# Pool work interleaved with the edge-row gathers of the attention phase

A Trainium2 kernel in raw Bass, reviewed for correctness before it was run.

## The reference

~~~python
import numpy as np
import jax
import jax.numpy as jnp
def _softmax(x, axis=-1):
    return jax.nn.softmax(x, axis=axis)
def _gelu(x):
    return jax.nn.gelu(x, approximate=True)
def _silu(x):
    return jax.nn.silu(x)
def _sigmoid(x):
    return jax.nn.sigmoid(x)
def _layernorm(x, axis=-1, eps=1e-05):
    m = jnp.mean(x, axis=axis, keepdims=True)
    v = jnp.var(x, axis=axis, keepdims=True)
    return (x - m) / jnp.sqrt(v + eps)
def _scatter_add(tgt, idx, src, axis=0):
    return tgt.at[idx].add(src)
def _segment_sum(src, seg, n):
    return jax.ops.segment_sum(src, seg, n)
kernel_name = 'mk_gps_d1_gnn_r8_ccc980'
def setup_inputs(seed: int=0):
    np.random.seed(seed)
    _w = jnp.asarray
    def _rec_inputs():
        import jax
        import jax.numpy as jnp
        _gk = jax.random.key(seed)
        x = -0.0003713 + 1 * jax.random.normal(jax.random.fold_in(_gk, 1), (6250, 256), jnp.float32)
        src = jax.random.randint(jax.random.fold_in(_gk, 2), (200000,), 0, 6250, jnp.int32)
        dst = jnp.minimum((6250 * jax.random.uniform(jax.random.fold_in(_gk, 3), (200000,)) ** 2.0).astype(jnp.int32), 49999)
        _o = jnp.argsort(dst, stable=True)
        src = src[_o]
        dst = dst[_o]
        return (x, src, dst)
    x, src, dst = _rec_inputs()
    def _L0_gnn_setup():
        import jax, jax.numpy as jnp
        import numpy as np
        N_NODES = 6250
        N_EDGES = 100000
        IN_DIM = 256
        N_HEADS = 4
        HEAD_DIM = 64
        NEG_SLOPE = 0.2
        def _gat_conv(x, edge_index, W, att_src, att_dst):
            n = x.shape[0]
            loops = jnp.arange(n, dtype=edge_index.dtype)
            src = jnp.concatenate([edge_index[0], loops])
            dst = jnp.concatenate([edge_index[1], loops])
            xp = (x @ W).reshape(n, N_HEADS, HEAD_DIM)
            a_src = jnp.einsum('nhc,hc->nh', xp, att_src)
            a_dst = jnp.einsum('nhc,hc->nh', xp, att_dst)
            e = jax.nn.leaky_relu(a_src[src] + a_dst[dst], NEG_SLOPE)
            e_max = jax.ops.segment_max(e, dst, num_segments=n)
            e_exp = jnp.exp(e - e_max[dst])
            denom = jax.ops.segment_sum(e_exp, dst, num_segments=n)
            alpha = e_exp / denom[dst]
            out = jax.ops.segment_sum(alpha[:, :, None] * xp[src], dst, num_segments=n)
            return out.reshape(n, N_HEADS * HEAD_DIM)
        key = jax.random.key(seed)
        k1, k2, k3, k4, k5 = jax.random.split(key, 5)
        x = jax.random.normal(k1, (N_NODES, IN_DIM), dtype=jnp.float32)
        edge_index = jax.random.randint(k2, (2, N_EDGES), 0, N_NODES, dtype=jnp.int64)
        w_scale = (2.0 / (IN_DIM + N_HEADS * HEAD_DIM)) ** 0.5
        W = jax.random.normal(k3, (IN_DIM, N_HEADS * HEAD_DIM), dtype=jnp.float32) * w_scale
        a_scale = (2.0 / (1 + HEAD_DIM)) ** 0.5
        att_src = jax.random.normal(k4, (N_HEADS, HEAD_DIM), dtype=jnp.float32) * a_scale
        att_dst = jax.random.normal(k5, (N_HEADS, HEAD_DIM), dtype=jnp.float32) * a_scale
        return {'x': x, 'edge_index': edge_index, 'W': W, 'att_src': att_src, 'att_dst': att_dst}
    _L0_gnn_all = _L0_gnn_setup()
    _L0_gnn_in = {k: v for k, v in _L0_gnn_all.items() if k in ('W', 'att_src', 'att_dst')}
    del _L0_gnn_all
    def _L0_mix_setup():
        import math
        import jax, jax.numpy as jnp
        import numpy as np
        EPS_DIV = 1e-07
        EPS_NORM = 1e-12
        def _l2_normalize(x, axis):
            n = jnp.sqrt(jnp.sum(x * x, axis=axis, keepdims=True))
            return x / jnp.maximum(n, EPS_NORM)
        key = jax.random.key(seed)
        ks = jax.random.split(key, 5)
        b, N, C = (8, 512, 256)
        x = jax.random.normal(ks[0], (b, N, C), dtype=jnp.float32)
        W_qkv = jax.random.normal(ks[1], (C, 3 * C), dtype=jnp.float32) * (1.0 / math.sqrt(C))
        b_qkv = jax.random.normal(ks[2], (3 * C,), dtype=jnp.float32) * 0.02
        W_out = jax.random.normal(ks[3], (C, C), dtype=jnp.float32) * (1.0 / math.sqrt(C))
        b_out = jax.random.normal(ks[4], (C,), dtype=jnp.float32) * 0.02
        return {'x': x, 'W_qkv': W_qkv, 'b_qkv': b_qkv, 'W_out': W_out, 'b_out': b_out}
    _L0_mix_all = _L0_mix_setup()
    _L0_mix_in = {k: v for k, v in _L0_mix_all.items() if k in ('W_qkv', 'b_qkv', 'W_out', 'b_out')}
    del _L0_mix_all
    def _L0_ffn_setup():
        import jax, jax.numpy as jnp
        import numpy as np
        BN_EPS = 0.001
        def _bn(h, g, b, m, v):
            return g * (h - m) * jax.lax.rsqrt(v + BN_EPS) + b
        key = jax.random.key(seed)
        ks = jax.random.split(key, 8)
        B, F, Df = (256, 64, 256)
        E, H, D = (8, 256, 256)
        s1 = 1.0 / np.sqrt(Df)
        s2 = 1.0 / np.sqrt(H)
        return {'x': jax.random.normal(ks[0], (B, F, Df), jnp.float32), 'Wr': jax.random.normal(ks[1], (Df, E), jnp.float32) * s1, 'br': jnp.zeros((E,), jnp.float32), 'W1': jax.random.normal(ks[2], (E, Df, H), jnp.float32) * s1, 'b1': jnp.zeros((E, H), jnp.float32), 'g1': jnp.ones((E, H), jnp.float32), 'be1': jnp.zeros((E, H), jnp.float32), 'm1': jnp.zeros((E, H), jnp.float32), 'v1': jnp.ones((E, H), jnp.float32), 'W2': jax.random.normal(ks[3], (E, H, H), jnp.float32) * s2, 'b2': jnp.zeros((E, H), jnp.float32), 'g2': jnp.ones((E, H), jnp.float32), 'be2': jnp.zeros((E, H), jnp.float32), 'm2': jnp.zeros((E, H), jnp.float32), 'v2': jnp.ones((E, H), jnp.float32), 'Wo': jax.random.normal(ks[4], (E, H, D), jnp.float32) * s2, 'bo': jnp.zeros((E, D), jnp.float32)}
    _L0_ffn_all = _L0_ffn_setup()
    _L0_ffn_in = {k: v for k, v in _L0_ffn_all.items() if k in ('Wr', 'br', 'W1', 'b1', 'g1', 'be1', 'm1', 'v1', 'W2', 'b2', 'g2', 'be2', 'm2', 'v2', 'Wo', 'bo')}
    del _L0_ffn_all
    return {'x': x, 'src': src, 'dst': dst, 'L0_gnn_W': _L0_gnn_in['W'], 'L0_gnn_att_src': _L0_gnn_in['att_src'], 'L0_gnn_att_dst': _L0_gnn_in['att_dst'], 'L0_mix_W_qkv': _L0_mix_in['W_qkv'], 'L0_mix_b_qkv': _L0_mix_in['b_qkv'], 'L0_mix_W_out': _L0_mix_in['W_out'], 'L0_mix_b_out': _L0_mix_in['b_out'], 'L0_ffn_Wr': _L0_ffn_in['Wr'], 'L0_ffn_br': _L0_ffn_in['br'], 'L0_ffn_W1': _L0_ffn_in['W1'], 'L0_ffn_b1': _L0_ffn_in['b1'], 'L0_ffn_g1': _L0_ffn_in['g1'], 'L0_ffn_be1': _L0_ffn_in['be1'], 'L0_ffn_m1': _L0_ffn_in['m1'], 'L0_ffn_v1': _L0_ffn_in['v1'], 'L0_ffn_W2': _L0_ffn_in['W2'], 'L0_ffn_b2': _L0_ffn_in['b2'], 'L0_ffn_g2': _L0_ffn_in['g2'], 'L0_ffn_be2': _L0_ffn_in['be2'], 'L0_ffn_m2': _L0_ffn_in['m2'], 'L0_ffn_v2': _L0_ffn_in['v2'], 'L0_ffn_Wo': _L0_ffn_in['Wo'], 'L0_ffn_bo': _L0_ffn_in['bo']}
def reference(x, src, dst, L0_gnn_W, L0_gnn_att_src, L0_gnn_att_dst, L0_mix_W_qkv, L0_mix_b_qkv, L0_mix_W_out, L0_mix_b_out, L0_ffn_Wr, L0_ffn_br, L0_ffn_W1, L0_ffn_b1, L0_ffn_g1, L0_ffn_be1, L0_ffn_m1, L0_ffn_v1, L0_ffn_W2, L0_ffn_b2, L0_ffn_g2, L0_ffn_be2, L0_ffn_m2, L0_ffn_v2, L0_ffn_Wo, L0_ffn_bo):
    import jax
    import jax.numpy as jnp
    def _L0_gnn_ref(x, edge_index, W, att_src, att_dst):
        import jax, jax.numpy as jnp
        import numpy as np
        N_NODES = 6250
        N_EDGES = 100000
        IN_DIM = 256
        N_HEADS = 4
        HEAD_DIM = 64
        NEG_SLOPE = 0.2
        def _gat_conv(x, edge_index, W, att_src, att_dst):
            n = x.shape[0]
            loops = jnp.arange(n, dtype=edge_index.dtype)
            src = jnp.concatenate([edge_index[0], loops])
            dst = jnp.concatenate([edge_index[1], loops])
            xp = (x @ W).reshape(n, N_HEADS, HEAD_DIM)
            a_src = jnp.einsum('nhc,hc->nh', xp, att_src)
            a_dst = jnp.einsum('nhc,hc->nh', xp, att_dst)
            e = jax.nn.leaky_relu(a_src[src] + a_dst[dst], NEG_SLOPE)
            e_max = jax.ops.segment_max(e, dst, num_segments=n)
            e_exp = jnp.exp(e - e_max[dst])
            denom = jax.ops.segment_sum(e_exp, dst, num_segments=n)
            alpha = e_exp / denom[dst]
            out = jax.ops.segment_sum(alpha[:, :, None] * xp[src], dst, num_segments=n)
            return out.reshape(n, N_HEADS * HEAD_DIM)
        y = _gat_conv(x, edge_index, W, att_src, att_dst)
        return jax.nn.relu(y)
    def _L0_mix_ref(x, W_qkv, b_qkv, W_out, b_out):
        import math
        import jax, jax.numpy as jnp
        import numpy as np
        EPS_DIV = 1e-07
        EPS_NORM = 1e-12
        def _l2_normalize(x, axis):
            n = jnp.sqrt(jnp.sum(x * x, axis=axis, keepdims=True))
            return x / jnp.maximum(n, EPS_NORM)
        b, N, C = x.shape
        qkv = x @ W_qkv + b_qkv
        q, k, v = jnp.split(qkv, 3, axis=2)
        q = q - jnp.mean(q, axis=2, keepdims=True)
        k = k - jnp.mean(k, axis=2, keepdims=True)
        q2 = q * q
        k2 = k * k
        q2s = jnp.sum(q2, axis=2, keepdims=True)
        k2s = jnp.sum(k2, axis=2, keepdims=True)
        k2 = _l2_normalize(k2 / (k2s + EPS_DIV), axis=-2)
        q2 = _l2_normalize(q2 / (q2s + EPS_DIV), axis=-1)
        kv = jnp.einsum('bnc,bnd->bcd', k2, v)
        t2 = jnp.einsum('bnc,bcd->bnd', q2, kv) / math.sqrt(N)
        attn = v + t2
        return attn @ W_out + b_out
    def _L0_ffn_ref(x, Wr, br, W1, b1, g1, be1, m1, v1, W2, b2, g2, be2, m2, v2, Wo, bo):
        import jax, jax.numpy as jnp
        import numpy as np
        BN_EPS = 0.001
        def _bn(h, g, b, m, v):
            return g * (h - m) * jax.lax.rsqrt(v + BN_EPS) + b
        feat = jnp.mean(x, axis=0)
        w = jax.nn.softmax(feat @ Wr + br, axis=-1)
        h = jnp.einsum('bfd,edh->bfeh', x, W1) + b1
        h = jax.nn.relu(_bn(h, g1, be1, m1, v1))
        h = jnp.einsum('bfeh,ehk->bfek', h, W2) + b2
        h = jax.nn.relu(_bn(h, g2, be2, m2, v2))
        y = jnp.einsum('bfeh,ehd->bfed', h, Wo) + bo
        return jnp.einsum('bfed,fe->bfd', y, w)
    edge_index = jnp.stack([src, dst])
    xn = _layernorm(x, axis=-1)
    x = x + _L0_gnn_ref(xn, edge_index, L0_gnn_W, L0_gnn_att_src, L0_gnn_att_dst) + _L0_mix_ref(xn[None], L0_mix_W_qkv, L0_mix_b_qkv, L0_mix_W_out, L0_mix_b_out)[0]
    x = x + _L0_ffn_ref(_layernorm(x, axis=-1)[None], L0_ffn_Wr, L0_ffn_br, L0_ffn_W1, L0_ffn_b1, L0_ffn_g1, L0_ffn_be1, L0_ffn_m1, L0_ffn_v1, L0_ffn_W2, L0_ffn_b2, L0_ffn_g2, L0_ffn_be2, L0_ffn_m2, L0_ffn_v2, L0_ffn_Wo, L0_ffn_bo)[0]
    return x
_drawn_inputs = setup_inputs
def setup_inputs(seed=0):
    import zlib
    import numpy as np
    out = dict(_drawn_inputs(seed))
    spreads = {'L0_ffn_br': (0.0, 0.318),
     'L0_ffn_b1': (0.0, 0.449),
     'L0_ffn_g1': (1.0, 0.2),
     'L0_ffn_be1': (0.0, 0.455),
     'L0_ffn_m1': (0.0, 0.442),
     'L0_ffn_v1': (1.0, 0.6),
     'L0_ffn_b2': (0.0, 0.32),
     'L0_ffn_g2': (1.0, 0.2),
     'L0_ffn_be2': (0.0, 0.336),
     'L0_ffn_m2': (0.0, 0.332),
     'L0_ffn_v2': (1.0, 0.6),
     'L0_ffn_bo': (0.0, 0.1)}
    factors = {'L0_mix_b_out': 4.111}
    for name, (base, spread) in spreads.items():
        noise = np.random.default_rng([zlib.crc32(name.encode()), seed]).standard_normal(out[name].shape)
        drawn = base * np.exp(spread * noise) if base else spread * noise
        out[name] = jnp.asarray(drawn.astype(out[name].dtype))
    for name, factor in factors.items():
        out[name] = (out[name] * factor).astype(out[name].dtype)
    return out
~~~

## The kernel before

This version passed the check below.

Parts that the change does not touch are left out, as marked.

~~~python
from contextlib import ExitStack
import numpy as np
import concourse.bass as bass
from concourse import mybir
ALU = mybir.AluOpType
ACT = mybir.ActivationFunctionType
AX = mybir.AxisListType.X
F32 = mybir.dt.float32
BF16 = mybir.dt.bfloat16
I32 = mybir.dt.int32
P = 128
N, D = 6250, 256
HEADS, HD = 4, 64
NB = -(-N // P)
NPAD = NB * P
EDGES = 200000
CH = 4
GE = CH * P
NG = -(-EDGES // GE)
NX = NB - 1
SV = 8
NS = -(-(NG + NX) // SV)
NVT = 448
TT = NVT * CH // P
LROWS = NVT + 1
NODST = 7000
BIG = 1.0e34
HC = HD + 1
RW = HEADS * HC
TW = RW + HEADS
MW = 2 * D + 2
E, LN_EPS, BN_EPS, DIV_EPS, NORM_EPS = 8, 1e-5, 1e-3, 1e-7, 1e-12
IB = 7
NI = NB // IB
IN_ = IB * P
HN = IN_ // 2
SLOPE = 0.2
ONE = 1
C_ID, C_IOTA, C_VALID, C_GLAST, C_THR, C_W = 0, P, 2 * P, 2 * P + NB, 2 * P + NB + 1, 2 * P + NB + 2
# ... lines 40 to 53 left out
class Mem:
# ... lines 55 to 57 left out
    def sb(self, name, shape, dt=F32):
        return self.ctx.enter_context(self.nc.sbuf_tensor(name, shape, dt))
    def ps(self, name, shape, dt=F32):
        return self.ctx.enter_context(self.nc.psum_tensor(name, shape, dt))
    def sem(self, name):
        Mem.sems.append(self.nc.alloc_semaphore(name=name))
# ... lines 64 to 67 left out
    def start_counts(self, ahead=()):
        with self.nc.Block() as block:
            @block.gpsimd
            def _(pool):
                for c in self.counts:
                    pool.sem_inc(c, ONE)
                for c, n in ahead:
                    pool.sem_inc(c, n)
    @staticmethod
    def clear(nc):
# ... lines 78 to 97 left out
def edge_lists(nc, io, dr, K, W):
    with ExitStack() as ctx:
# ... lines 100 to 127 left out
        with nc.Block() as block:
# ... lines 129 to 149 left out
            @block.gpsimd
            def _(pool):
                pool.wait_ge(idx_ready, ONE + 1)
                for k, name in enumerate(("src", "dst")):
                    pool.indirect_dma_start(xrows[:, k, :], None, io[name],
                                            bass.IndirectOffsetOnAxis(ap=gidx[:, 0:1], axis=0)).then_inc(gathered, 16)
            @block.tensor
# ... lines 157 to 314 left out
def project(nc, io, dr, K):
    with ExitStack() as ctx:
# ... lines 317 to 358 left out
        with nc.Block() as block:
# ... lines 360 to 379 left out
                        load(q, i * (2 * IN_) + (q + 2) * IN_)
                        store(1 - q, i, q + 1)
                sp.wait_ge(xn_d, ONE + (NI - 2) * IB)
                load(0, (NI - 1) * IN_)
                store(1, 0, NI - 2)
                store(0, 0, NI - 1)
                sp.wait_ge(pad_stored, 16 * len(pads))
                for s in (xnt_stored, rows_stored):
                    for q in range(2):
                        sp.wait_ge(s[q], 16 + 16 * ((NI + 1 - q) // 2))
            @block.gpsimd
            def _(pool):
                pool.memset(k_acc[:], 0.0).then_inc(added, 1)
                pool.memset(kk_acc[:], 0.0).then_inc(added, 1)
                def back(q, t, u, ahead):
                    pool.wait_ge(kn_d, ONE + t(IB) + IB)
                    pool.wait_ge(added, ONE + t(2) + 2)
                    pool.tensor_tensor(k_acc[:], k_acc[:], k7[:], ALU.add).then_inc(added, 1)
                    pool.wait_ge(kk_d, ONE + t(IB) + IB)
                    pool.tensor_tensor(kk_acc[:], kk_acc[:], kk7[:], ALU.add).then_inc(added, 1)
                pipeline(pool, lambda q, t, u: None, back)
            @block.tensor
            def _(pe):
                pe.wait_ge(set_, ONE + 4)
                pe.matmul(ps_a[:, :], zeros[:, 0:P], zeros[:, :], start=True, stop=False, skip_group_check=True)
                def front(q, t, u):
                    for j in range(IB):
                        pe.wait_ge(xn_d, ONE + t(IB) + (j + 1))
                        pe.wait_ge(xnt_d, ONE + t(IB) + max(j - 1, 0))
                        for kh in range(2):
                            mm = pe.transpose(ps_t[j % 2][:, kh * P:(kh + 1) * P], xn7[q][:, j, kh * P:(kh + 1) * P],
                                              K.cst[:, C_ID:C_ID + P])
                        mm.then_inc(turned, 1)
                def back(q, t, u, ahead):
                    for j in range(IB):
                        pe.wait_ge(xnt_d, ONE + t(IB) + (j + 1))
                        pe.wait_ge(kb_d, ONE + t(IB) + max(j - 1, 0))
                        for kh in range(2):
                            mm = pe.matmul(ps_k[j % 2][:, 0:D], xnt7[q][:, j, kh, :], K.wk[:, kh, :],
                                           start=(kh == 0), stop=(kh == 1))
                        mm.then_inc(k_d, 1)
                        pe.wait_ge(rows_d, ONE + t(IB) + max(j - 1, 0))
                        for kh in range(2):
                            mm = pe.matmul(ps_p[j % 2][:, 0:D + 2 * HEADS], xnt7[q][:, j, kh, :], K.wcat[:, kh, :],
                                           start=(kh == 0), stop=(kh == 1))
                        mm.then_inc(proj_d, 1)
                    for j in range(IB):
                        pe.wait_ge(kn_d, ONE + t(IB) + (j + 1))
                        for kh in range(2):
                            mm = pe.matmul(ps_a[:, kh * D:(kh + 1) * D], xn7[q][:, j, kh * P:(kh + 1) * P], k7[:, j, :],
                                           start=False, stop=False, skip_group_check=True)
                        mm.then_inc(sums_d, 1)
                    if ahead:
                        front(*ahead)
                pipeline(pe, front, back)
                pe.wait_ge(col_d, ONE + 2)
                for k in range(2):
                    for kh in range(2):
                        pe.matmul(ps_s[:, 2 * k + kh:2 * k + kh + 1], col[:, k, kh * P:(kh + 1) * P], ones[:, 0:1],
                                  start=True, stop=True).then_inc(col_mm, 1)
                pe.wait_ge(fin, ONE + 2)
                for mh in range(2):
                    for kh in range(2):
                        pe.matmul(ps_p[mh][:, 0:D], att[:, kh, mh * P:(mh + 1) * P], K.wvo[:, kh, :],
                                  start=(kh == 0), stop=(kh == 1)).then_inc(end_mm, 1)
            @block.scalar
            def _(act):
                def front(q, t, u):
                    act.wait_ge(var_d, ONE + t(1) + 1)
                    act.activation(var[:, 1, :], var[:, 0, :], ACT.Sqrt).then_inc(std_d, 1)
                def back(q, t, u, ahead):
                    for j in range(IB):
                        act.wait_ge(kb_d, ONE + t(IB) + (j + 1))
                        act.activation(k7[:, j, :], k7[:, j, :], ACT.Square, accum_out=ks7[:, 0, j:j + 1]).then_inc(k2_d, 1)
                        if j == 0:
                            act.wait_ge(rows_stored[q], u(16) + 16)
                            act.wait_ge(init_d, ONE + t(2))
                        act.wait_ge(proj_d, ONE + t(IB) + (j + 1))
                        act.copy(rows7[q][:, j, 0:RW].rearrange("p (h c) -> p h c", c=HC)[:, :, 0:HD],
                                 ps_p[j % 2][:, 0:D].rearrange("p (h c) -> p h c", c=HD))
                        act.copy(rows7[q][:, j, RW:RW + 2 * HEADS], ps_p[j % 2][:, D:D + 2 * HEADS]).then_inc(rows_d, 1)
                    act.wait_ge(rows_d, ONE + t(IB) + IB)
                    act.dma_start(dr["table"][bass.ds(t(IN_), IN_), :].rearrange("(j p) c -> p j c", p=P),
                                  rows7[q][:, :, 0:TW]).then_inc(rows_stored[q], 16)
                    act.wait_ge(added, ONE + t(2) + 2)
                    for j in range(IB):
                        act.wait_ge(kn_d, ONE + t(IB) + (j + 1))
                        act.activation(kk7[:, j, :], k7[:, j, :], ACT.Square).then_inc(kk_d, 1)
                        if j == 0 and ahead:
                            front(*ahead)
                pipeline(act, front, back)
                act.wait_ge(fin, ONE + 2)
                act.activation(ssb[:, 4:6], ssb[:, 2:4], ACT.Sqrt).then_inc(end_sq, 1)
            @block.vector
            def _(dve):
                dve.memset(ones[:], 1.0).then_inc(set_, 1)
                dve.memset(zeros[:], 0.0).then_inc(set_, 1)
                for q in range(2):
                    dve.memset(rows7[q][:], 1.0).then_inc(set_, 1)
                def stat(j, q, t, u):
                    if j == 0:
                        dve.wait_ge(x_in[q], u(16) + 16)
                    dve.bn_stats(stats[:, j, :], x7[q][:, j, :]).then_inc(stats_d, 1)
                def variance(q, t, u):
                    dve.wait_ge(stats_d, ONE + t(IB) + IB)
                    settle(dve, settled)
                    for j in range(IB):
                        dve.bn_aggr(mv[:, j, :], stats[:, j, :]).then_inc(aggr_d, 1)
                    dve.wait_ge(aggr_d, ONE + t(IB) + IB)
                    dve.tensor_scalar(var[:, 0, :].unsqueeze(2), mv[:, :, 1:2], LN_EPS, None, ALU.add).then_inc(var_d, 1)
                def norm(q, t, u):
                    dve.wait_ge(std_d, ONE + t(1) + 1)
                    dve.reciprocal(var[:, 1, :], var[:, 1, :]).then_inc(rstd_d, 1)
                    dve.wait_ge(rstd_d, ONE + t(1) + 1)
                    for j in range(IB):
                        dve.tensor_scalar(xn7[q][:, j, :], x7[q][:, j, :], mv[:, j, 0:1], var[:, 1, j:j + 1],
                                          ALU.subtract, ALU.mult).then_inc(xn_d, 1)
                def turn(q, t, u):
                    dve.wait_ge(xnt_stored[q], u(16) + 16)
                    for j in range(IB):
                        dve.wait_ge(turned, ONE + t(IB) + (j + 1))
                        dve.tensor_copy(xnt7[q][:, j, :, :].rearrange("p k n -> p (k n)"), ps_t[j % 2][:, 0:2 * P]).then_inc(xnt_d, 1)
                def front(q, t, u):
                    for j in range(IB):
                        stat(j, q, t, u)
                    variance(q, t, u)
                    norm(q, t, u)
                    turn(q, t, u)
                def back(q, t, u, ahead):
                    dve.wait_ge(sums_d, ONE + t(IB))
                    dve.wait_ge(kk_d, ONE + t(IB))
                    dve.wait_ge(added, ONE + t(2) + 1)
                    for j in range(IB):
                        dve.wait_ge(k_d, ONE + t(IB) + (j + 1))
                        dve.tensor_tensor(k7[:, j, :], ps_k[j % 2][:, 0:D], K.bk[:], ALU.add).then_inc(kb_d, 1)
                        if ahead:
                            stat(j, *ahead)
                    if ahead:
                        variance(*ahead)
                    dve.wait_ge(k2_d, ONE + t(IB) + IB)
                    dve.tensor_scalar(ks7[:, 1, :], ks7[:, 0, :], DIV_EPS, None, ALU.add).then_inc(r1_d, 1)
                    dve.wait_ge(r1_d, ONE + t(1) + 1)
                    dve.reciprocal(ks7[:, 2, :], ks7[:, 1, :]).then_inc(r2_d, 1)
                    dve.wait_ge(r2_d, ONE + t(1) + 1)
                    dve.tensor_tensor(ks7[:, 1, :], ks7[:, 2, :], K.cst[:, bass.ds(t(IB) + C_VALID, IB)], ALU.mult).then_inc(r3_d, 1)
                    dve.wait_ge(r3_d, ONE + t(1) + 1)
                    for j in range(IB):
                        dve.tensor_scalar(k7[:, j, :], k7[:, j, :], ks7[:, 1, j:j + 1], None, ALU.mult).then_inc(kn_d, 1)
                    if ahead:
                        norm(*ahead)
                    dve.wait_ge(rows_d, ONE + t(IB) + IB)
                    settle(dve, settled)
                    at = bass.ds(t(IB), IB)
                    dve.tensor_copy(K.acc[:, at, :], rows7[q][:, :, 0:RW]).then_inc(init_d, 1)
                    dve.tensor_copy(K.state[:, at, :], rows7[q][:, :, RW:RW + 2 * HEADS]).then_inc(init_d, 1)
                    if ahead:
                        turn(*ahead)
                pipeline(dve, front, back)
                link = chain(dve, dch)
                dve.wait_ge(added, ONE + 2 * NI + 2)
                for k, a in enumerate((k_acc, kk_acc)):
                    dve.tensor_reduce(col[:, k, :], a[:].rearrange("p j c -> p c j"), AX, ALU.add).then_inc(col_d, 1)
                dve.wait_ge(sums_d, ONE + NI * IB)
                dve.tensor_copy(att[:], ps_a[:].rearrange("p (a b) -> p a b", b=D)).then_inc(fin, 1)
                dve.wait_ge(col_mm, ONE + 4)
                dve.tensor_copy(ssb[:, 0:4], ps_s[:, 0:4]).then_inc(fin, 1)
                link(dve.memset(K.kvw[:, :, D:D + 1], 1.0))
                dve.wait_ge(end_sq, ONE + 1)
                link(dve.tensor_scalar(ssb[:, 6:8], ssb[:, 4:6], NORM_EPS, float(N) ** 0.5, ALU.max, ALU.mult))
                link(dve.reciprocal(ssb[:, 6:8], ssb[:, 6:8]))
                dve.wait_ge(end_mm, ONE + 4)
                for mh in range(2):
                    link(dve.scalar_tensor_tensor(K.kvw[:, mh, 0:D], K.bvw[:], ssb[:, mh:mh + 1], ps_p[mh][:, 0:D],
                                                  ALU.mult, ALU.add))
                    link(dve.tensor_scalar(K.kvw[:, mh, 0:D], K.kvw[:, mh, 0:D], ssb[:, 6 + mh:7 + mh], None, ALU.mult))
def attend(nc, dr, K):
    with ExitStack() as ctx:
        m = Mem(nc, ctx)
        xg = [m.sb(f"xg{q}", [P, SV, CH, TW]) for q in range(2)]
        idx = [m.sb(f"idx{q}", [P, SV * CH], I32) for q in range(2)]
        hot = [m.sb(f"hot{q}", [P, SV, CH, P], BF16) for q in range(2)]
        hotw = [m.sb(f"hotw{q}", [P, CH, P]) for q in range(2)]
        hot_t = m.sb("hot_t", [P, SV, CH * P], BF16)
        y = [m.sb(f"y{q}", [P, CH, RW]) for q in range(2)]
        dlist = [m.sb(f"dlist{q}", [HEADS * SV, GE], I32) for q in range(2)]
        dbig = m.sb("dbig", [HEADS * SV, GE])
        step_ = m.sb("seg_step", [HEADS * SV, GE])
        asrc = m.sb("asrc", [P, CH, HEADS, SV])
        fmax = m.sb("fmax", [HEADS * SV, GE])
        tails = m.sb("tails", [P, 2, SV, CH, HEADS])
        tail = m.sb("tail", [P, SV, CH, 3 * HEADS + 1], BF16)
        pair_rest = m.sb("pair_rest", [P, 2, HEADS * SV])
        pair = m.sb("pair", [P, 3, 2 * HEADS, SV], BF16)
        st = m.sb("st", [P, 4 + 3 * HEADS * SV])
        sv_ = m.sb("sv", [P, HEADS * SV])
        gone = m.sb("gone", [P, SV])
        zz = m.sb("zz", [P, 4, HEADS * SV])
        fo = m.sb("fo", [P, HEADS * SV])
        sc = m.sb("sc", [P, SV * CH * HEADS])
        w = m.sb("w", [P, SV * CH, HEADS])
        ps_t, ps_fm, ps_l, ps_q = (m.ps(n, [P, 512]) for n in ("ps_at", "ps_fm", "ps_l", "ps_q"))
        NM = 3 * HEADS + 1
        ps_f, ps_m = ps_fm[:, 0:CH * HEADS * SV], ps_fm[:, CH * HEADS * SV:CH * HEADS * SV + SV * NM]
        xb = m.sb("xb", [P, 2, P])
        q2t, q4t = m.sb("q2t", [P, 2, P]), m.sb("q4t", [P, 2, P])
        mixed = m.sb("mixed", [P, MW])
        xb_in, mix_out = m.sem("xb_in"), m.sem("mix_out")
        ps_o = [m.ps(f"ps_o{i}", [P, 2 * CH * P], BF16) for i in range(2)]
        ps_y = [m.ps(f"ps_y{i}", [P, 512]) for i in range(2)]
        got = [[m.sem(f"gathered{q}_{v}") for v in range(SV)] for q in range(2)]
        settled = m.count("settled_a")
        dl_in = [m.sem(f"dlist_in{q}") for q in range(2)]
        (idx_d, hot_d, dbig_d, step_d, at_d, fmax_d, ft_d, tail_d, sm_d, loaded, gone_d, sv_d, mx_d, run_d,
         saved, old1, old_d, z_d, lk_d, fa_d, fo_d, ho_d, ht_d, look_d, s1_d, s2_d, s3_d, s4_d, w_d,
         vo_d, qt_d, q2_d, q4_d, mix_d, mixc_d, hotw_d, ya_d, msum_d, tp1_d, tp2_d, tp3_d, pp_d, z1_d, lk1_d,
         y_d, py_d, sc_d, acc_d, as_d) = map(m.count, (
            "idx_staged", "hot_built", "dst_scaled", "segments_done", "asrc_turned", "fmax_done", "fmax_turned",
            "tails_done", "max_summed", "state_loaded", "gone_done", "sv_done", "max_with_state", "running_max",
            "state_saved", "old_shifted", "old_done", "fold_z", "fold_leaky", "fold_arg", "fold_done", "hot_turned",
            "hot_t_done", "looked_up", "score_z", "score_leaky", "score_less", "score_capped",
            "weights_done", "values_copied", "q_turned", "q_squared", "q_fourth", "mix_products", "mix_copied", "hot_widened", "y_done_act", "max_joined", "tail_first", "tail_second", "tail_third",
            "pair_parts", "max_shifted", "max_leaky", "y_done", "y_summed", "acc_scaled", "acc_done", "asrc_packed"))
        YV = CH - 1
        SN, S0, S1, S2 = 1, 1, 1 + HEADS * SV, 1 + 2 * HEADS * SV
        def hv(t, at):
            return t[:, at:at + HEADS * SV].rearrange("p (h v) -> p h v", v=SV)
        def steps(eng, body):
            with eng.Fori(0, NS // 2) as i:
                for q in range(2):
                    body(q, i, lambda k, q=q, i=i: i * (2 * k) + q * k)
            if NS % 2:
                body(0, NS // 2, lambda k: (NS - 1) * k)
        m.start_counts(((mix_out, 16), (y_d, 2 * SV), (ya_d, 2 * SV), (dbig_d, 1)))
        with nc.Block() as block:
            @block.gpsimd
            def _(pool):
                def body(q, i, n):
                    pool.wait_ge(idx_d, ONE + n(1) + 1)
                    for v in range(SV):
                        pool.wait_ge(y_d, ONE + n(SV) + (v + 1))
                        pool.wait_ge(ya_d, ONE + n(SV) + (v + 1))
                        settle(pool, settled)
                        for j in range(CH):
                            c = v * CH + j
                            pool.indirect_dma_start(
                                xg[q][:, v, j, :], None, dr["table"],
                                bass.IndirectOffsetOnAxis(ap=idx[q][:, c:c + 1], axis=0)).then_inc(got[q][v], 16)
                steps(pool, body)
            @block.sync
            def _(sp):
                def body(q, i, n):
                    sp.wait_ge(qt_d, ONE + n(1))
                    settle(sp, settled)
                    sp.dma_start(xb[:].rearrange("p k n -> p (k n)"),
                                 dr["xnt"][bass.ds(n(1), 1)].rearrange("o p c -> (o p) c")).then_inc(xb_in, 16)
                    sp.wait_ge(dbig_d, ONE + n(1))
                    for h in range(HEADS):
                        sp.dma_start(dlist[q][h * SV:(h + 1) * SV, :],
                                     dr["dst"][bass.ds(n(SV), SV), :]).then_inc(dl_in[q], 16)
                    sp.wait_ge(mixc_d, ONE + n(1) + 1)
                    settle(sp, settled)
                    sp.dma_start(dr["mix"][bass.ds(n(P), P), :], mixed[:]).then_inc(mix_out, 16)
                steps(sp, body)
                sp.wait_ge(mix_out, 16 + 16 * NS)
            @block.scalar
            def _(act):
                def body(q, i, n):
                    act.wait_ge(dl_in[q], i * (16 * HEADS) + 16 * HEADS)
                    act.wait_ge(step_d, ONE + n(2))
                    act.mul(dbig[:], dlist[q][:], BIG).then_inc(dbig_d, 1)
                    for v in range(SV):
                        act.wait_ge(got[q][v], i * (16 * CH) + 16 * CH)
                    act.wait_ge(at_d, ONE + n(CH))
                    act.copy(asrc[:], xg[q][:, :, :, RW:TW].rearrange("p v j h -> p j h v")).then_inc(as_d, 1)
                    act.wait_ge(look_d, ONE + n(1))
                    for p in range(SV // 2):
                        act.wait_ge(ho_d, ONE + n(SV // 2) + (p + 1))
                        act.copy(hot_t[:, 2 * p:2 * p + 2, :].rearrange("p v n -> p (v n)"), ps_o[p % 2][:]).then_inc(ht_d, 1)
                    act.wait_ge(qt_d, ONE + n(1) + 1)
                    act.wait_ge(mix_d, ONE + n(1))
                    act.wait_ge(mix_out, n(16) + 16)
                    for mh in range(2):
                        act.activation(q2t[:, mh, :], ps_q[:, mh * P:(mh + 1) * P], ACT.Square,
                                       bias=K.bqc[:, mh:mh + 1]).then_inc(q2_d, 1)
                    act.wait_ge(q2_d, ONE + n(2) + 2)
                    act.activation(q4t[:], q2t[:], ACT.Square).then_inc(q4_d, 1)
                    act.copy(mixed[:, D + 2:MW], ps_q[:, D:2 * D]).then_inc(vo_d, 1)
                    for v in range(2):
                        widen(v, q, n)
                    act.wait_ge(mix_d, ONE + n(1) + 1)
                    act.copy(mixed[:, 0:D + 2], ps_q[:, 0:D + 2]).then_inc(mixc_d, 1)
                    act.wait_ge(fa_d, ONE + n(1) + 1)
                    act.wait_ge(acc_d, ONE + n(SV))
                    act.activation(fo[:], zz[:, 3, :], ACT.Exp).then_inc(fo_d, 1)
                    act.wait_ge(s4_d, ONE + n(1) + 1)
                    act.activation(w[:], sc[:].rearrange("p (c h) -> p c h", h=HEADS), ACT.Exp).then_inc(w_d, 1)
                    for v in range(SV):
                        if v >= 2:
                            widen(v, q, n)
                        act.wait_ge(w_d, ONE + n(1) + 1)
                        act.wait_ge(py_d, ONE + n(SV) + max(v - 1, 0))
                        for h in range(HEADS):
                            at = slice(h * HC, (h + 1) * HC)
                            mul = act.activation(y[v % 2][:, YV, at], xg[q][:, v, YV, at], ACT.Copy,
                                                 scale=w[:, v * CH + YV, h:h + 1])
                        mul.then_inc(ya_d, 1)
                def widen(v, q, n):
                    act.wait_ge(hot_d, ONE + n(4) + 4)
                    act.wait_ge(py_d, ONE + n(SV) + max(v - 1, 0))
                    act.copy(hotw[v % 2][:], hot[q][:, v, :, :]).then_inc(hotw_d, 1)
                steps(act, body)
            @block.tensor
            def _(pe):
                ident = K.cst[:, C_ID:C_ID + P]
                def body(q, i, n):
                    pe.wait_ge(fmax_d, ONE + n(1))
                    pe.wait_ge(as_d, ONE + n(1) + 1)
                    for j in range(CH):
                        pe.transpose(ps_t[0:HEADS * SV, j * P:(j + 1) * P],
                                     asrc[:, j, :, :].rearrange("p h v -> p (h v)"), ident).then_inc(at_d, 1)
                    pe.wait_ge(hot_d, ONE + n(4) + 4)
                    for v in range(SV):
                        p = v // 2
                        pe.wait_ge(ht_d, ONE + n(SV // 2) + max(p - 1, 0))
                        for j in range(CH):
                            at = (v % 2 * CH + j) * P
                            mm = pe.transpose(ps_o[p % 2][:, at:at + P], hot[q][:, v, j, :], K.cstb[:, 0:P])
                        if v % 2:
                            mm.then_inc(ho_d, 1)
                    pe.wait_ge(fmax_d, ONE + n(1) + 1)
                    pe.wait_ge(tail_d, ONE + n(2))
                    settle(pe, settled)
                    for j in range(CH):
                        pe.transpose(ps_f[:, j * HEADS * SV:(j + 1) * HEADS * SV], fmax[:, j * P:(j + 1) * P],
                                     ident[0:HEADS * SV, 0:HEADS * SV]).then_inc(ft_d, 1)
                    pe.wait_ge(xb_in, n(16) + 16)
                    pe.wait_ge(mixc_d, ONE + n(1))
                    for mh in range(2):
                        for kh in range(2):
                            mm = pe.matmul(ps_q[:, mh * P:(mh + 1) * P], K.wq[:, kh, mh * P:(mh + 1) * P], xb[:, kh, :],
                                           start=(kh == 0), stop=(kh == 1))
                    for kh in range(2):
                        mm = pe.matmul(ps_q[:, D:2 * D], xb[:, kh, :], K.wvo[:, kh, :], start=(kh == 0), stop=(kh == 1))
                    mm.then_inc(qt_d, 1)
                    pe.wait_ge(tp3_d, ONE + n(1) + 1)
                    pe.wait_ge(sv_d, ONE + n(1))
                    for v in range(SV):
                        for j in range(CH):
                            mm = pe.matmul(ps_m[:, v * NM:(v + 1) * NM], hot[q][:, v, j, :], tail[:, v, j, :],
                                           start=(j == 0), stop=(j == CH - 1))
                    mm.then_inc(sm_d, 1)
                    pe.wait_ge(q4_d, ONE + n(1) + 1)
                    pe.wait_ge(vo_d, ONE + n(1) + 1)
                    for kh in range(2):
                        pe.matmul(ps_q[:, 0:D + 1], q2t[:, kh, :], K.kvw[:, kh, :], start=(kh == 0), stop=(kh == 1))
                    for kh in range(2):
                        mm = pe.matmul(ps_q[:, D + 1:D + 2], q4t[:, kh, :], K.kvw[:, kh, D:D + 1], start=(kh == 0), stop=(kh == 1))
                    mm.then_inc(mix_d, 1)
                    pe.wait_ge(ht_d, ONE + n(SV // 2) + SV // 2)
                    pe.wait_ge(pp_d, ONE + n(8) + 8)
                    pe.wait_ge(s3_d, ONE + n(1))
                    for v in range(SV):
                        for j in range(CH):
                            c = v * CH + j
                            for k in range(3):
                                mm = pe.matmul(ps_l[:, c * 8:c * 8 + 8], hot_t[:, v, j * P:(j + 1) * P], pair[:, k, :, v],
                                               start=(k == 0), stop=(k == 2))
                    mm.then_inc(look_d, 1)
                    for v in range(SV):
                        pe.wait_ge(hotw_d, ONE + n(SV) + (v + 1))
                        pe.wait_ge(y_d, ONE + n(SV) + (2 * SV + v + 1))
                        pe.wait_ge(acc_d, ONE + n(SV) + max(v - 1, 0))
                        for j in range(CH):
                            if j == YV:
                                pe.wait_ge(ya_d, ONE + n(SV) + (2 * SV + v + 1))
                            mm = pe.matmul(ps_y[v % 2][:, 0:RW], hotw[v % 2][:, j, :], y[v % 2][:, j, :],
                                           start=(j == 0), stop=(j == CH - 1))
                        mm.then_inc(py_d, 1)
                steps(pe, body)
            @block.vector
            def _(dve):
                dve.memset(st[:], 0.0).then_inc(gone_d, 1)
                dve.wait_ge(gone_d, ONE + 1)
                flat = HEADS * SV
                def build(part, q, at):
                    k = SV // 4
                    rel = K.rel[:, bass.ds(at + part * (k * CH), k * CH)]
                    dve.tensor_tensor(hot[q][:, part * k:(part + 1) * k, :, :].rearrange("p v j n -> p (v j) n"),
                                      bc(K.cstb[:, P:2 * P], 1, k * CH), bc(rel, 2, P), ALU.is_equal).then_inc(hot_d, 1)
                for q in range(2):
                    dve.tensor_copy(idx[q][:], K.ix[:, q * SV * CH:(q + 1) * SV * CH]).then_inc(idx_d, 1)
                for part in range(4):
                    build(part, 0, 0)
                def body(q, i, n):
                    nxt = 1 - q, n(SV * CH) + SV * CH
                    dve.wait_ge(dbig_d, ONE + n(1) + 2)
                    dve.memset(step_[:, 0:1], 0.0).then_inc(step_d, 1)
                    dve.tensor_tensor(step_[:, 1:GE], dbig[:, 0:GE - 1], dbig[:, 1:GE], ALU.subtract).then_inc(step_d, 1)
                    dve.wait_ge(step_d, ONE + n(2) + 2)
                    dve.wait_ge(at_d, ONE + n(CH) + CH)
                    dve.tensor_tensor_scan(fmax[:], step_[:], ps_t[0:flat, :], -BIG, ALU.add, ALU.max).then_inc(fmax_d, 1)
                    words = [dve.value_load(K.blk[0:1, bass.ds(n(2) + k, 1)], min_val=0, max_val=(1 << 24) - 1)
                             for k in range(2)]
                    blk = [nc.s_assert_within(dve.snap((words[v // 4] >> (6 * (v % 4))) & 63), 0, NB - 1, skip_runtime_bounds_check_because="destinations are nodes")
                           for v in range(SV)]
                    last = K.last[:, bass.ds(n(SV * CH), SV * CH)].rearrange("p (v j) -> p v j", j=CH)
                    dve.wait_ge(ft_d, ONE + n(CH) + CH)
                    dve.wait_ge(sm_d, ONE + n(1))
                    kept = ps_f[:, 0:CH * flat].rearrange("p (j h v) -> p h v j", h=HEADS, v=SV)
                    parts = [tail[:, :, :, k * HEADS:(k + 1) * HEADS] for k in range(3)]
                    dve.tensor_tensor(parts[0].rearrange("p v j h -> p h v j"), kept, bc(last, 1, HEADS), ALU.mult).then_inc(tp1_d, 1)
                    dve.tensor_tensor(tails[:, 0].rearrange("p v j h -> p h v j"), kept, bc(last, 1, HEADS), ALU.mult).then_inc(tail_d, 1)
                    dve.tensor_copy(tail[:, :, :, 3 * HEADS], last).then_inc(tail_d, 1)
                    dve.wait_ge(tp1_d, ONE + n(1) + 1)
                    dve.wait_ge(tail_d, ONE + n(2) + 2)
                    dve.tensor_tensor(tails[:, 1], tails[:, 0], parts[0], ALU.subtract).then_inc(msum_d, 1)
                    dve.wait_ge(msum_d, ONE + n(2) + 1)
                    dve.tensor_copy(parts[1], tails[:, 1]).then_inc(tp2_d, 1)
                    dve.wait_ge(tp2_d, ONE + n(1) + 1)
                    dve.tensor_tensor(parts[2], tails[:, 1], parts[1], ALU.subtract).then_inc(tp3_d, 1)
                    dve.wait_ge(saved, ONE + n(SV))
                    dve.wait_ge(look_d, ONE + n(1))
                    dve.wait_ge(hotw_d, ONE + n(SV))
                    settle(dve, settled)
                    if not isinstance(i, int):
                        dve.tensor_copy(idx[q][:], K.ix[:, bass.ds(n(SV * CH) + 2 * SV * CH, SV * CH)]).then_inc(idx_d, 1)
                    build(1, *nxt)
                    for v in range(SV):
# ... lines 808 to 898 left out
def experts(nc, io, dr, K):
    with ExitStack() as ctx:
# ... lines 901 to 927 left out
        S = {k: m.count("s_" + k) for k in names.split()}
        HALF = (IB + 1) // 2
        NPR = 2 * IB
        HB = 8
# ... lines 932 to 1136 left out
def graph_layer(nc, io):
    with ExitStack() as ctx:
        m = Mem(nc, ctx)
        Mem.sems = []
        dr = {"src": nc.dram_tensor("list_src", [LROWS, GE], I32).ap(),
              "dst": nc.dram_tensor("list_dst", [LROWS, GE], I32).ap(),
              "table": nc.dram_tensor("edge_table", [NPAD, TW], F32).ap(),
              "xnt": nc.dram_tensor("xn_turned", [NS, P, D], F32).ap(),
              "mix": nc.dram_tensor("mix_rows", [NS * P, MW], F32).ap()}
# ... lines 1146 to 1155 left out
        with ExitStack() as lists:
# ... lines 1157 to 1162 left out
            with ExitStack() as early:
# ... lines 1164 to 1166 left out
                with ExitStack() as given:
                    W = Given(Mem(nc, given), io, K)
# ... lines 1169 to 1174 left out
def kernel(**inputs):
# ... lines 1176 to 1211 left out
    io = {k: nc.dram_tensor(f"in_{k}", v.shape, mybir.dt.from_np(v.dtype), kind="ExternalInput").ap()
          for k, v in given.items()}
    io["out"] = nc.dram_tensor("out_x", (NPAD, D), F32, kind="ExternalOutput").ap()
# ... lines 1215 to 1218 left out
~~~

## The change

The attention phase issues 32 indirect gathers per step from the Pool queue, four per 512-edge vector, back to back. This version puts a small piece of Pool work after each gather: a memset of a [128, 128] scratch tile that no other instruction uses. The aim is to space out the gather issue and descriptor generation while leaving the data flow, the semaphores and the arithmetic of the phase as they were.

~~~diff
--- before.py
+++ after.py
@@ -556,8 +556,9 @@
     with ExitStack() as ctx:
         m = Mem(nc, ctx)
         xg = [m.sb(f"xg{q}", [P, SV, CH, TW]) for q in range(2)]
         idx = [m.sb(f"idx{q}", [P, SV * CH], I32) for q in range(2)]
+        spacer = m.sb("spacer", [P, P])
         hot = [m.sb(f"hot{q}", [P, SV, CH, P], BF16) for q in range(2)]
         hotw = [m.sb(f"hotw{q}", [P, CH, P]) for q in range(2)]
         hot_t = m.sb("hot_t", [P, SV, CH * P], BF16)
         y = [m.sb(f"y{q}", [P, CH, RW]) for q in range(2)]
@@ -623,8 +624,9 @@
                             c = v * CH + j
                             pool.indirect_dma_start(
                                 xg[q][:, v, j, :], None, dr["table"],
                                 bass.IndirectOffsetOnAxis(ap=idx[q][:, c:c + 1], axis=0)).then_inc(got[q][v], 16)
+                            pool.memset(spacer[:], 0.0)
                 steps(pool, body)
             @block.sync
             def _(sp):
                 def body(q, i, n):
~~~

## The check

The check is the build for the chip, then a run in the instruction-level simulator with its race detector on. The run must end, and the outputs must be finite and agree with the reference within bounds. The ways it can end:

A. it passes
B. a data race: two accesses to the same memory (SBUF, PSUM or DRAM) that nothing orders, a PSUM bank conflict among them
C. a semaphore race: a wait that different increments can meet, or an increment or clear that is not ordered with a wait and can change what the wait sees
D. deadlock or hang: instructions wait on each other for ever, whether the build finds the cycle, the simulator stops, or the run times out
E. NaN or inf turns up in an output or on the way
F. wrong values: finite, but they differ from the reference by more than the check allows
G. a read of memory that was never written or still holds another tile's data, or an access out of bounds
H. the build refuses the kernel: no space, an operand or instruction that the hardware rules do not allow, or a check of the builder such as low-precision accumulation
I. the chip stops the program with an error

## The review, before the run

**What changes.** `attend` gains one SBUF tensor, `spacer` ([P, P] fp32, 512 bytes per partition). Pool runs `pool.memset(spacer[:], 0.0)` after every `indirect_dma_start`. The memset has no `then_inc`, and no wait mentions it.

**Gather path: safe.**
- `xg[q][:, v, j, :]` keeps its guards, the waits on `y_d` and `ya_d` at `ONE + n(SV) + (v + 1)`. Both counts start 2*SV ahead, which matches the two buffers.
- Each `got[q][v]` still receives CH increments of 16 per trip, against `i * (16 * CH) + 16 * CH`.
- `idx[q]` is rewritten by DVE only after `at_d`. That follows `as_d` of the same step, which follows every `got` wait. A slower Pool only delays this chain.

**Semaphores and deadlock: safe.** No increment or wait is added or moved. Nothing can wait on the memset, so no cycle can form. There are 55 × 32 = 1760 extra memsets of 128 elements each, too few to threaten the run time.

**Values, NaN, uninitialised reads: safe.** `spacer` is never read. The memset covers exactly its own tensor, is fp32 into SBUF and is a normal Pool operation.

**Space.**
- The visible attend tensors come to about 125 KB per partition. `xg` takes 67.6 KB and `hot` 16.4 KB.
- `K.acc` is 49 × 260 × 4 = 51 KB. The index, `rel` and `last` lists, weights and constants add perhaps 25 to 35 KB.
- The total is near 200 to 210 KB, against about 213 KB usable (the Trainium skill, "SBUF — State Buffer": 224 KiB less the 16 KiB descriptor scratch).
- Another 512 bytes probably fits. Part of `K` is not shown, so a refusal cannot be excluded.

**End of the block.** The last memset is not waited for by any instruction before `spacer` is freed and `experts` takes the memory. This relies on the block boundary draining Pool. It is probably sound, but no line in the loop guarantees it.

**The spacer against itself: least trusted.**
- Within one `v` there are four memsets of the same 512 bytes on all 128 partitions. Between two of them stands only an `indirect_dma_start`, which waits for nothing that the memset signals.
- Across `v`, the waits are on `y_d` and `ya_d`. Across trips there is also `idx_d`. None of these is incremented by a memset.
- So memset j=1 overwrites memset j=0 with only Pool's program order between them. The Trainium skill ("GPSIMD Engine Reference") says consecutive Pool instructions are no barrier between its cores and that completion holds back only what waits on the semaphore.
- On silicon each core rewrites its own 16 partitions with the same zero, so the result is harmless. A detector that looks for ordering rather than values can still report write-after-write.

**How the rest of the kernel treats one engine.**
- Pool's own accumulations wait on themselves: `pool.memset(k_acc[:], 0.0).then_inc(added, 1)`, then `pool.wait_ge(added, ONE + t(2) + 2)`.
- DVE waits on `stats_d` before `bn_aggr`, and on `gone_d` after clearing `st`.
- ACT's four multiplies into `y` signal only on the last, but they write disjoint columns.
- The one visible overlap without a wait is PE accumulating in PSUM, which completes in order by design.
- No visible Pool, DVE or ACT code overwrites its own earlier output without a completion wait in the chain.

The argument for a pass is a detector that accepts in-order writes from one engine. The visible code supports that only for PE. A self-wait on a dedicated count, or a separate slice per memset with a wait before reuse, would close the point.

Chances: A 0.33, B 0.50, C 0.02, D 0.02, E 0.01, F 0.01, G 0.01, H 0.09, I 0.01.

Forecast: B.

## The result

The version failed with a data race.

~~~text
RaceCondition: Single-core race (core 0)
WRITE(spacer) without proper synchronization with prior op WRITE(spacer) which is Pool instruction #27, but this WRITE is only synchronized with Pool instructions through #25.
Prior Instruction I-1742 :  PL Memset out=[dt.float32@spacer_set:[[128, 128], [1, 128]]] mode=Const constant=0 
Current Instruction I-1746 :  PL Memset out=[dt.float32@spacer_set:[[128, 128], [1, 128]]] mode=Const constant=0 
~~~

## The repair

A later version passed the same check. Against the failing version:

~~~diff
--- before.py
+++ after.py
@@ -583,18 +583,19 @@
         ps_f, ps_m = ps_fm[:, 0:CH * HEADS * SV], ps_fm[:, CH * HEADS * SV:CH * HEADS * SV + SV * NM]
         xb = m.sb("xb", [P, 2, P])
         q2t, q4t = m.sb("q2t", [P, 2, P]), m.sb("q4t", [P, 2, P])
         mixed = m.sb("mixed", [P, MW])
         xb_in, mix_out = m.sem("xb_in"), m.sem("mix_out")
         ps_o = [m.ps(f"ps_o{i}", [P, 2 * CH * P], BF16) for i in range(2)]
         ps_y = [m.ps(f"ps_y{i}", [P, 512]) for i in range(2)]
         got = [[m.sem(f"gathered{q}_{v}") for v in range(SV)] for q in range(2)]
         settled = m.count("settled_a")
+        spaced = m.count("spaced")
         dl_in = [m.sem(f"dlist_in{q}") for q in range(2)]
         (idx_d, hot_d, dbig_d, step_d, at_d, fmax_d, ft_d, tail_d, sm_d, loaded, gone_d, sv_d, mx_d, run_d,
          saved, old1, old_d, z_d, lk_d, fa_d, fo_d, ho_d, ht_d, look_d, s1_d, s2_d, s3_d, s4_d, w_d,
          vo_d, qt_d, q2_d, q4_d, mix_d, mixc_d, hotw_d, ya_d, msum_d, tp1_d, tp2_d, tp3_d, pp_d, z1_d, lk1_d,
          y_d, py_d, sc_d, acc_d, as_d) = map(m.count, (
             "idx_staged", "hot_built", "dst_scaled", "segments_done", "asrc_turned", "fmax_done", "fmax_turned",
             "tails_done", "max_summed", "state_loaded", "gone_done", "sv_done", "max_with_state", "running_max",
             "state_saved", "old_shifted", "old_done", "fold_z", "fold_leaky", "fold_arg", "fold_done", "hot_turned",
             "hot_t_done", "looked_up", "score_z", "score_leaky", "score_less", "score_capped",
@@ -619,19 +620,20 @@
                     for v in range(SV):
                         pool.wait_ge(y_d, ONE + n(SV) + (v + 1))
                         pool.wait_ge(ya_d, ONE + n(SV) + (v + 1))
                         settle(pool, settled)
                         for j in range(CH):
                             c = v * CH + j
                             pool.indirect_dma_start(
                                 xg[q][:, v, j, :], None, dr["table"],
                                 bass.IndirectOffsetOnAxis(ap=idx[q][:, c:c + 1], axis=0)).then_inc(got[q][v], 16)
-                            pool.memset(spacer[:], 0.0)
+                            pool.wait_ge(spaced, ONE + n(SV * CH) + c)
+                            pool.memset(spacer[:], 0.0).then_inc(spaced, 1)
                 steps(pool, body)
             @block.sync
             def _(sp):
                 def body(q, i, n):
                     sp.wait_ge(qt_d, ONE + n(1))
                     settle(sp, settled)
                     sp.dma_start(xb[:].rearrange("p k n -> p (k n)"),
                                  dr["xnt"][bass.ds(n(1), 1)].rearrange("o p c -> (o p) c")).then_inc(xb_in, 16)
                     sp.wait_ge(dbig_d, ONE + n(1))
~~~

## Which parts matter

Each of these was run through the same check:

- only the part of the repair at lines 592 to 592 (from `dl_in = [m.sem(f"dlist_in{q}") for q in range(2)]`) of the failing version: failed with a data race, as before

## Why

**The fault.** The loop over `j` now ends with `pool.memset(spacer[:], 0.0)`. This line runs CH = 4 times for each `v`. Every time it writes the same [128, 128] fp32 tile in full, and it has no `then_inc`.

Inside one `v`, the only line of code between two memsets is the next `pool.indirect_dma_start(...)`. That gather signals `got[q][v]`, which ACT waits for and Pool does not. When Pool reaches the next memset it has therefore waited on nothing that shows the previous memset finished. With no semaphore on the memset, no wait can name its completion directly.

The message says this directly. The prior write to `spacer` is Pool instruction #27, and the current write is ordered only after Pool instructions through #25. Both printed instructions are `PL Memset` on the whole of `spacer_set`. The detector does not count Pool's program order as ordering between two Pool writes, and it does not ask whether the values are equal.

The earlier code met that standard. `k_acc` is cleared with `.then_inc(added, 1)` and touched again only after `pool.wait_ge(added, ONE + t(2) + 2)`.

**The repair.**
- `spaced = m.count("spaced")` creates a count before `start_counts`, which raises each count to ONE.
- `pool.memset(spacer[:], 0.0).then_inc(spaced, 1)` ties an increment to each memset's completion.
- `pool.wait_ge(spaced, ONE + n(SV * CH) + c)` stands before each memset.

In step s, with s from 0 to 54, `n(SV * CH) + c` is 32·s + c. That is exactly the number of memsets issued earlier. The first wait asks for 1 and passes at once. The last asks for 1 + 32·54 + 31 = 1760, after 1759 memsets. Each memset thus waits for all earlier ones, across `v`, both `q`, the loop trips and the odd last step.

This is a real ordering, so the repair cures the race and does not merely hide it.

**Which lines matter.** The count declaration alone was run and failed with a data race as before. A semaphore that no instruction in the loop raises or waits on orders nothing there. The increment and the wait in the loop are therefore needed as well. By reading, the increment without the wait would leave the race. The wait without the increment would stop at the second memset, which asks for 2 while the count stays at 1. Neither was run.

**Not settled.** The body of `settle` is left out, so the lines shown do not tell what ordered the write through #25. It is also open whether memsets in different `v` would race, because the tool reports one pair. Removing the memset and the `spacer` tensor returns the version that passed.

## On a chip

Very probably only the checker objects: every write stores the same zero, nothing reads `spacer`, and by the Trainium skill's "GPSIMD Engine Reference" each Pool core serves its own 16 partitions of every instruction. This rests on that page and the code, since no chip run is shown. A write of changing data that a different core then reads could go wrong, because that page says consecutive Pool instructions are no barrier between cores.

## The review in hindsight

The review chose B and named a pair of the reported kind, though the message does not give `j`: "memset j=1 overwrites memset j=0 with only Pool's program order between them." What decided it was to ask which semaphore a memset increments, find none, and compare with the Pool code for `k_acc`, which waits on its own memset through `added`.

One point was left open. Of the waits across `v` the review says "None of these is incremented by a memset", which is true but does not by itself show whether those pairs are ordered. The body of `settle` is left out, and it may order Pool's earlier work without any increment on the memset itself. The tool's "through #25" shows that some earlier Pool work was ordered. The pairs inside one `v` did not depend on this, so the forecast stood.

Its worry about the last memset at the end of the block did not matter to this check: the repaired version adds no wait after that memset and passed.

## What to carry to other kernels

Scratch writes that nobody reads still need ordering: a second write to the same bytes from the same Pool queue must wait for the first one's completion under this detector. When an instruction is added in a loop, ask which semaphore it raises and which wait before its next run covers that value. A declared count orders nothing until an increment and a wait use it, as the partial run shows.
